# A change to a kernel

A Trainium2 kernel in Tile for eight cores. Each change is traced through the code before it is run; then its result is given, and at the end why.

## The inputs

From the reference program:

~~~python
kernel_name = 'mk_prb_d1_jaxref_r4_88d2cc'
~~~

The reference program's inputs, by name, type and shape, before any split over the cores:

~~~text
L0_attn_x: bfloat16 [16, 512, 256]
L0_attn_Wq: bfloat16 [256, 256]
L0_attn_Wk: bfloat16 [256, 256]
L0_attn_Wv: bfloat16 [256, 256]
L0_attn_Wo: bfloat16 [256, 256]
L0_attn_qn_w: bfloat16 [16]
L0_attn_kn_w: bfloat16 [16]
L0_ffn_centroids: bfloat16 [8, 256]
L0_ffn_ln_g: bfloat16 [256]
L0_ffn_ln_b: bfloat16 [256]
L0_ffn_w1: bfloat16 [8, 256, 1024]
L0_ffn_b1: bfloat16 [8, 1024]
L0_ffn_w2: bfloat16 [8, 1024, 256]
L0_ffn_b2: bfloat16 [8, 256]
~~~

## The kernel

This version passes the check below. Parts that the changes do not touch are left out, as marked.

~~~python
import numpy as np
from statistics import NormalDist
import concourse.bass as bass
import concourse.tile as tile
from concourse import mybir
F32 = mybir.dt.float32
BF16 = mybir.dt.bfloat16
I32 = mybir.dt.int32
ALU = mybir.AluOpType
ACT = mybir.ActivationFunctionType
AX = mybir.AxisListType
GROUPS = [list(range(8))]
SH8 = ("core_a", "core_b", "hbm")
ZS = 33.0
ROUNDS = 3
NS = 24
HALFWIN = 16.0
def input_shard_spec():
    return {
        "L0_ffn_w1": (SH8, None, None),
        "L0_ffn_b1": (SH8, None),
        "L0_ffn_w2": (SH8, None, None),
        "L0_ffn_b2": (SH8, None),
    }
def kernel(tc, ins, outs):
    nc = tc.nc
    with nc.allow_non_contiguous_dma("small parameter loads"):
        _body(tc, nc, ins, outs)
def _body(tc, nc, ins, outs):
    out = outs[0]
    x2 = ins["L0_attn_x"][:, :, :].rearrange("b n d -> (b n) d")
    pid = nc.partition_id()
    V, S, G, T = nc.vector, nc.scalar, nc.gpsimd, nc.tensor
# ... lines 34 to 38 left out
    cols = np.stack([par == 0, par == 1, ar(128)], 1).astype(float)
# ... lines 40 to 45 left out
    half = HALFWIN / dens
    def row(v):
        return np.broadcast_to(np.asarray(v, float).reshape(-1), (128, np.size(v)))
    parts = [("ident", ident), ("ones", ones), ("tri", tri), ("cols", cols), ("hsel", hsel_c), ("hexp", hexp_c), ("ions", row(ar(NS))),
# ... lines 50 to 62 left out
    sc_all = nc.dram_tensor("sc_all", [8, 8, 1024], F32)
    h_all = nc.dram_tensor("h_all", [2, 8, 128, 1024], BF16)
    slot_d = nc.dram_tensor("slot_d", [8448, 1], I32)
    ktok_d = nc.dram_tensor("ktok_d", [8192, 8], F32)
    from contextlib import ExitStack
    with ExitStack() as es:
        P = es.enter_context(tc.sbuf_pool(name="P", bufs=1))
        W = es.enter_context(tc.sbuf_pool(name="W", bufs=2))
# ... lines 71 to 74 left out
        def ptile(shape, dt, name):
            return P.tile(shape, dt, name=name)
        def gps(shape, dt, name):
            return ps_g.tile(shape, dt, name=name, tag="g")
        def cps(shape, dt, name):
            return ps_c.tile(shape, dt, name=name, tag="c")
        def aps_(shape, dt, name):
            return ps_s.tile(shape, dt, name=name, tag="sp")
        WT = {}
        def wtr(n):
            WT[n] = ptile([128, 2, 256], BF16, "T" + n)
            wps = aps_([128, 2, 256], BF16, "wps")
            for a in range(2):
                for k in range(2):
                    T.transpose(wps[:, k, a * 128:(a + 1) * 128], wraw[n][:, a, k * 128:(k + 1) * 128], idb[:])
            V.tensor_copy(out=WT[n][:], in_=wps[:])
        qkf = ptile([128, 2], F32, "qkf")
        qw = ptile([128, 1], F32, "qw")
        hsel = ptile([128, 32], BF16, "hsel")
        hexp = ptile([128, 128], BF16, "hexp")
        qh = ptile([128, 2, 1024], BF16, "qh")
        kh = ptile([128, 2, 2, 1024], BF16, "kh")
        def prologue(b):
            bs = slice(b * 512, b * 512 + 512)
            def evac(out, in_):
                if b == 0:
                    S.activation(out=out, in_=in_, func=ACT.Copy)
                else:
                    V.tensor_copy(out=out, in_=in_)
            for j in range(b * 4, b * 4 + 4):
                V.tensor_scalar(out=xn[:, j, :], in0=xo[:, j, :], scalar1=mean[:, j:j + 1], scalar2=rr[:, 0, j:j + 1], op0=ALU.subtract, op1=ALU.mult)
            xps = aps_([128, 4, 2, 128], BF16, "xps2")
            for j in range(4):
                for k in range(2):
                    T.transpose(xps[:, j, k, :], xn[:, b * 4 + j, k * 128:(k + 1) * 128], idb[:])
            evac(xT[:, b * 4:b * 4 + 4], xps[:])
            yield
            qk = W.tile([128, 4, 512], BF16, name="qk", bufs=1)
            sq = W.tile([128, 4, 512], BF16, name="sq", bufs=1)
            for ni, n in enumerate(["Wk", "Wq"]):
                qps = aps_([128, 2, 512], F32, "qps")
                for dt in range(2):
                    for k in range(2):
                        T.matmul(qps[:, dt, :], lhsT=WT[n][:, k, dt * 128:(dt + 1) * 128], rhs=xT[:, b * 4:b * 4 + 4, k, :], start=(k == 0), stop=(k == 1))
                evac(qk[:, ni * 2:ni * 2 + 2, :], qps[:])
                V.tensor_tensor(out=sq[:, ni * 2:ni * 2 + 2, :], in0=qk[:, ni * 2:ni * 2 + 2, :], in1=qk[:, ni * 2:ni * 2 + 2, :], op=ALU.mult)
                yield
            msp = aps_([128, 512], F32, "msp")
            for i in range(4):
                T.matmul(msp[32 * i:32 * i + 32, :], lhsT=hsel[:], rhs=sq[:, i, :], start=True, stop=True)
            rl = W.tile([128, 512], F32, name="rl", bufs=1)
            S.activation(out=rl[:], in_=msp[:], func=ACT.Ln, bias=epsr[:])
            rsq = W.tile([128, 512], BF16, name="rsq", bufs=1)
            S.activation(out=rsq[:], in_=rl[:], func=ACT.Exp, scale=-0.5)
            yield
            for dt in range(2):
                for ni in range(2):
                    i = ni * 2 + dt
                    rp = aps_([128, 512], F32, "rp")
                    T.matmul(rp[:], lhsT=hexp[32 * i:32 * i + 32, :], rhs=rsq[32 * i:32 * i + 32, :], start=True, stop=True)
                    if ni == 1:
                        V.scalar_tensor_tensor(out=qh[:, dt, bs], in0=rp[:], scalar=qw[:], in1=qk[:, i, :], op0=ALU.mult, op1=ALU.mult)
                    else:
                        for pr in range(2):
                            V.scalar_tensor_tensor(out=kh[:, dt, pr, bs], in0=rp[:], scalar=C("cols")[:, pr:pr + 1], in1=qk[:, i, :], op0=ALU.mult, op1=ALU.mult)
                yield
            for j in range(b * 4, b * 4 + 4):
                vps = aps_([128, 256], F32, "vps")
                for k in range(2):
                    T.matmul(vps[:], lhsT=xT[:, j, k, :], rhs=WT["Wv"][:, k, :], start=(k == 0), stop=(k == 1))
                V.tensor_copy(out=va[:, j, :, 0:16], in_=vps[:].rearrange("p (h d) -> p h d", d=16))
                if j % 2:
                    yield
        def pro0():
            wtr("Wk")
            wtr("Wq")
            V.tensor_copy(out=qkf[:], in_=qk16[:])
            V.tensor_scalar(out=qw[:], in0=qkf[:, 0:1], scalar1=qkf[:, 1:2], scalar2=0.25, op0=ALU.mult, op1=ALU.mult)
            G.tensor_copy(out=hsel[:], in_=C("hsel"))
            G.tensor_copy(out=hexp[:], in_=C("hexp"))
            pg = prologue(0)
            for step in range(5):
                next(pg)
            wtr("Wv")
            for _ in pg:
                pass
            wtr("Wo")
        S.preload_act_table_set("natural_log_exp_and_others")
        cen = ptile([8, 256], BF16, "cen")
        nc.scalar.dma_start(out=cen[:], in_=ins["L0_ffn_centroids"][:, :])
        g8 = ptile([8, 256], BF16, "g8")
        nc.scalar.dma_start(out=g8[:], in_=ins["L0_ffn_ln_g"][:].partition_broadcast(8))
        xo = ptile([128, 8, 256], BF16, "xo")
        xv = x2[bass.ds(pid * 1024, 1024), :].rearrange("(b p j) d -> b p j d", p=128, j=4)
        nc.sync.dma_start(out=xo[:, 0:4], in_=xv[0])
        nc.sync.dma_start(out=xo[:, 4:8], in_=xv[1])
        cst = ptile([128, o], F32, "cst")
        nc.scalar.dma_start(out=cst[:], in_=pack_d[:, :])
        def C(n):
            return cst[:, offs[n][0]:offs[n][1]]
        wraw = {}
# ... lines 176 to 178 left out
        qk16 = ptile([128, 2], BF16, "qk16")
# ... lines 180 to 187 left out
        G.tensor_scalar(out=idb[:], in0=iod[:], scalar1=0.0, scalar2=None, op0=ALU.is_equal)
# ... lines 189 to 194 left out
        G.tensor_copy(out=io256b[:], in_=io256[:])
        va = ptile([128, 8, 16, 17], BF16, "va")
        G.memset(va[:], 1.0)
        xT = ptile([128, 8, 2, 128], BF16, "xT")
        xn = ptile([128, 8, 256], BF16, "xn")
        st = ptile([128, 8, 6], F32, "st")
        mv = ptile([128, 8, 2], F32, "mv")
        mean = mv[:, :, 0]
        rr = ptile([128, 4, 8], F32, "rr")
# ... lines 204 to 207 left out
        RE = {mybir.EngineType.PE, mybir.EngineType.DVE, mybir.EngineType.Activation}
        with tc.manual_schedule(engines=RE):
            def xtr(h):
                xps = ps_s.tile([128, 4, 2, 128], BF16, name="xps", tag="sp")
                for j in range(4):
                    for k in range(2):
                        T.transpose(xps[:, j, k, :], xo[:, h * 4 + j, k * 128:(k + 1) * 128], idb[:])
                S.activation(out=xT[:, h * 4:h * 4 + 4], in_=xps[:], func=ACT.Copy)
            def stats(h):
                js = slice(h * 4, h * 4 + 4)
                for j in range(h * 4, h * 4 + 4):
                    V.bn_stats(out=st[:, j, :], in_=xo[:, j, :])
                for j in range(h * 4, h * 4 + 4):
                    V.bn_aggr(out=mv[:, j, :], in_=st[:, j, :])
                S.activation(out=rr[:, 2, js], in_=mv[:, js, 1], func=ACT.Ln, scale=1.0 + 1e-5, bias=eps10[:])
                S.activation(out=rr[:, 1, js], in_=rr[:, 2, js], func=ACT.Exp, scale=-0.5)
            def r1(h):
                js = slice(h * 4, h * 4 + 4)
                S.activation(out=rr[:, 3, js], in_=mv[:, js, 1], func=ACT.Ln, bias=eps5[:])
                S.activation(out=rr[:, 0, js], in_=rr[:, 3, js], func=ACT.Exp, scale=-0.5)
            cg = ptile([8, 256], F32, "cg")
            csum = ptile([8, 2], F32, "csum")
            V.scalar_tensor_tensor(out=cg[:], in0=cen[:], scalar=1.0, in1=g8[:], op0=ALU.mult, op1=ALU.mult, accum_out=csum[:, 0:1])
            V.tensor_scalar(out=csum[:, 0:1], in0=csum[:, 0:1], scalar1=-1.0 / 256, scalar2=None, op0=ALU.mult)
            V.tensor_scalar(out=cg[:], in0=cg[:], scalar1=csum[:, 0:1], scalar2=None, op0=ALU.add)
            c3 = ptile([8, 3, 256], BF16, "c3")
            cjunk = ptile([8, 256], F32, "cjunk")
# ... lines 235 to 241 left out
            cinv = ptile([8, 1], F32, "cinv")
            S.activation(out=cinv[:], in_=csum[:, 1:2], func=ACT.Ln)
            S.activation(out=cinv[:], in_=cinv[:], func=ACT.Exp, scale=-0.5)
            cT_ps = gps([128, 2, 3, 8], BF16, "cT_ps")
            for k in range(2):
# ... lines 247 to 249 left out
            V.tensor_copy(out=cT[:], in_=cT_ps[:])
            xtr(0)
            stats(0)
            xtr(1)
            stats(1)
            for h in range(2):
                js = slice(h * 4, h * 4 + 4)
                for j in range(h * 4, h * 4 + 4):
                    for k in range(2):
                        T.matmul(sps[:, j, :], lhsT=xT[:, j, k, :], rhs=cT[:, k].rearrange("p a b -> p (a b)"), start=(k == 0), stop=(k == 1))
                V.tensor_reduce(out=key[:, js], in_=sps[:, js].rearrange("p j (s e) -> p j e s", s=3), axis=AX.X, op=ALU.add)
                V.tensor_tensor(out=key[:, js], in0=key[:, js], in1=rr[:, 1, js].unsqueeze(2).to_broadcast([128, 4, 8]), op=ALU.mult)
                kps = gps([8, 512], F32, "kps")
                for j in range(4):
                    T.transpose(kps[:, j * 128:(j + 1) * 128], key[:, h * 4 + j, :], C("ident"))
                kdst = kT[:, h * 512:h * 512 + 512].rearrange("e (p j) -> e j p", j=4)
                ksrc = kps[:].rearrange("e (j p) -> e j p", j=4)
                if h == 0:
                    S.activation(out=kdst, in_=ksrc, func=ACT.Copy, scale=cinv[:], bias=0.5)
                else:
                    V.tensor_scalar(out=kdst, in0=ksrc, scalar1=cinv[:], scalar2=0.5, op0=ALU.mult, op1=ALU.add)
            r1(0)
            r1(1)
            with tc.collective(replica_groups=GROUPS, shared_outs=[sc_all[:, :, :]], sems=1) as cc:
                (recv,) = cc.sems
                inc = cc.remote_dma_broadcast_einops(sc_all[:, :, :], kT[:], remote_sem=recv, repeat="R p f -> S R p f")
                cc.wait_inc(recv, inc, acquire=[sc_all[:, :, :]])
            K = ptile([128, 8, 64], F32, "K")
            for r in range(8):
                eng = nc.sync if r % 2 == 0 else nc.gpsimd
                nc.sync.dma_start(out=K[r * 16:(r + 1) * 16], in_=sc_all[r].rearrange("e (n c) -> n e c", c=64))
            pro0()
        trib = ptile([128, 128], BF16, "trib")
        G.tensor_copy(out=trib[:], in_=C("tri"))
        onesb = ptile([128, 128], BF16, "onesb")
# ... lines 285 to 287 left out
        lnb = ptile([128, 2], BF16, "lnb")
        nc.sync.dma_start(out=lng[:], in_=ins["L0_ffn_ln_g"][:].rearrange("(k p) -> p k", p=128))
        nc.sync.dma_start(out=lnb[:], in_=ins["L0_ffn_ln_b"][:].rearrange("(k p) -> p k", p=128))
        b1 = ptile([128, 8], BF16, "b1")
        nc.sync.dma_start(out=b1[:], in_=ins["L0_ffn_b1"][0, :].rearrange("(k p) -> p k", p=128))
# ... lines 293 to 301 left out
        def unit(b, dt, pr):
            if b not in ons:
                ons[b] = W.tile([128, 4, 256], BF16, name="on")
            on = ons[b]
            oacc = ps_o.tile([128, 4, 4, 17], F32, name="oacc")
            pts = {}
            for kt in range(4):
                for gg in range(2):
                    sp = ps_s.tile([128, 2, 512], F32, name="sp", tag="sp")
                    for g2 in range(2):
                        g = gg * 2 + g2
                        T.matmul(sp[:, g2, :], lhsT=kh[32 * g:32 * g + 32, dt, pr, b * 512 + kt * 128:b * 512 + (kt + 1) * 128], rhs=qh[32 * g:32 * g + 32, dt, b * 512:b * 512 + 512], start=True, stop=True)
                    pt = W.tile([128, 2, 512], BF16, name="pt", bufs=10)
                    S.activation(out=pt[:], in_=sp[:], func=ACT.Exp)
                    pts[kt, gg] = pt
                    yield
            for g in range(4):
                h = dt * 8 + 2 * g + pr
                for qt in range(4):
                    for kt in range(4):
                        T.matmul(oacc[:, qt, g, :], lhsT=pts[kt, g // 2][:, g % 2, qt * 128:(qt + 1) * 128], rhs=va[:, b * 4 + kt, h, :], start=(kt == 0), stop=(kt == 3))
            rc = W.tile([128, 4, 4], F32, name="rc")
            V.reciprocal(out=rc[:], in_=oacc[:, :, :, 16])
            V.tensor_tensor(out=on[:].rearrange("p q (d g r e) -> p q d g r e", d=2, g=4, r=2)[:, :, dt, :, pr, :], in0=oacc[:, :, :, 0:16], in1=rc[:].unsqueeze(3).to_broadcast([128, 4, 4, 16]), op=ALU.mult)
        def epilogue(b):
            for qt in range(4):
                j = b * 4 + qt
                tps = aps_([128, 2, 128], BF16, "tps")
                for k in range(2):
                    T.transpose(tps[:, k, :], ons[b][:, qt, k * 128:(k + 1) * 128], idb[:])
                oT = W.tile([128, 2, 128], BF16, name="oT")
                V.tensor_copy(out=oT[:], in_=tps[:])
                aps = aps_([128, 256], F32, "aps")
                for k in range(2):
                    T.matmul(aps[:], lhsT=oT[:, k, :], rhs=WT["Wo"][:, k, :], start=(k == 0), stop=(k == 1))
                V.tensor_tensor(out=xx[:, j, :], in0=aps[:], in1=xx[:, j, :], op=ALU.add)
        def chain():
            ka = ptile([128, 64, 8], F32, "ka")
            G.tensor_copy(out=ka[:], in_=K[:].rearrange("p e c -> p c e"))
            nc.sync.dma_start(out=ktok_d[:, :].rearrange("(p c) e -> p c e", p=128), in_=ka[:])
            D = ptile([128, 16, 64], F32, "D")
            G.memset(D[:, 0, :], 1.0)
            G.memset(D[:, 15, :], 0.0)
            cD = ptile([128, 16], F32, "cD")
            G.memset(cD[:, 0:1], 64.0)
            G.memset(cD[:, 15:16], 0.0)
            zero = ptile([128, 512], F32, "zero")
            G.memset(zero[:], 0.0)
            th = ptile([128, 7], F32, "th0t")
            V.tensor_copy(out=th[:], in_=C("th0"))
            lohi = ptile([128, 7, 2], F32, "lohi")
            upd = C("upd").rearrange("p (a e) -> p a e", a=2)
            for rnd in range(ROUNDS):
                cnt = W.tile([128, 8], F32, name="cnt")
                G.memset(cnt[:, 0:1], 64.0)
                prev = D[:, 0, :]
                for e in range(7):
                    al = W.tile([128, 64], F32, name="al", bufs=3)
                    V.scalar_tensor_tensor(out=al[:], in0=K[:, e, :], scalar=th[:, e:e + 1], in1=prev, op0=ALU.is_lt, op1=ALU.mult, accum_out=cnt[:, e + 1:e + 2])
                    prev = al[:]
                sc2 = W.tile([128, 2, 7], F32, name="sc2")
                V.tensor_tensor(out=sc2[:, 0, :], in0=cnt[:, 0:7], in1=upd[:, 0, :], op=ALU.mult)
                V.tensor_tensor(out=sc2[:, 1, :], in0=cnt[:, 1:8], in1=upd[:, 1, :], op=ALU.mult)
                tp = cps([128, 7], F32, "tp")
                T.matmul(tp[:], lhsT=C("ident"), rhs=th[:], start=True, stop=False)
                T.matmul(tp[:], lhsT=C("ones"), rhs=sc2[:, 0, :], start=False, stop=False)
                T.matmul(tp[:], lhsT=C("ones"), rhs=sc2[:, 1, :], start=False, stop=True)
                if rnd < ROUNDS - 1:
                    th = W.tile([128, 7], F32, name="th")
                    V.tensor_copy(out=th[:], in_=tp[:])
                else:
                    V.tensor_tensor(out=lohi[:], in0=tp[:].unsqueeze(2).to_broadcast([128, 7, 2]), in1=C("win").rearrange("p (e a) -> p e a", a=2), op=ALU.add)
            for e in range(7):
                V.scalar_tensor_tensor(out=D[:, 2 * e + 1, :], in0=K[:, e, :], scalar=lohi[:, e, 1:2], in1=D[:, 2 * e, :], op0=ALU.is_le, op1=ALU.mult, accum_out=cD[:, 2 * e + 1:2 * e + 2])
                V.scalar_tensor_tensor(out=D[:, 2 * e + 2, :], in0=K[:, e, :], scalar=lohi[:, e, 0:1], in1=D[:, 2 * e + 1, :], op0=ALU.is_lt, op1=ALU.mult, accum_out=cD[:, 2 * e + 2:2 * e + 3])
            vp = V.partition_id()
            Df = D[:].rearrange("p (e a) c -> p e a c", a=2)
            cDf = cD[:].rearrange("p (e a) -> p e a", a=2)
            own = ptile([128, 64], F32, "own")
            V.tensor_tensor(out=own[:], in0=Df[:, bass.ds(vp, 1), 0, :].squeeze(1), in1=Df[:, bass.ds(vp, 1), 1, :].squeeze(1), op=ALU.subtract)
            rows = ptile([128, 8], F32, "rows")
            V.tensor_tensor(out=rows[:], in0=cDf[:, :, 0], in1=cDf[:, :, 1], op=ALU.subtract)
            offp = cps([128, 24], F32, "offp")
            T.matmul(offp[:, 0:8], lhsT=C("tri"), rhs=rows[:], start=True, stop=True)
            T.matmul(offp[:, 8:16], lhsT=C("ones"), rhs=rows[:], start=True, stop=True)
            offs_t = ptile([128, 16], F32, "offs_t")
            V.tensor_copy(out=offs_t[:], in_=offp[:, 0:16])
            oo = ptile([128, 2], F32, "oo")
# ... lines 390 to 392 left out
            for k in range(NS // 8):
                V.max(out=mo[:, 8 * k:8 * k + 8], in_=own[:])
                if k < NS // 8 - 1:
                    own2 = W.tile([128, 64], F32, name="own2")
# ... lines 397 to 412 left out
            V.tensor_tensor(out=oh8[:], in0=hif[:].unsqueeze(2).to_broadcast([128, NS, 8]), in1=C("iota8h").unsqueeze(1).to_broadcast([128, NS, 8]), op=ALU.is_equal)
            rhs = ptile([128, NS, 16], BF16, "rhs")
            V.tensor_scalar(out=rhs[:, :, 0:8], in0=oh8[:], scalar1=C("cols")[:, 2:3], scalar2=None, op0=ALU.mult)
# ... lines 416 to 427 left out
            U = ptile([128, 7, 64], F32, "U")
# ... lines 429 to 442 left out
            V.tensor_copy(out=pl[:, :, 0], in_=C("cols")[:, 2:3].to_broadcast([128, 8]))
# ... lines 444 to 467 left out
                V.tensor_scalar(out=sp1[:], in0=C("cols")[:, 2:3], scalar1=1.0 / 8192, scalar2=1.0 + t / 64.0, op0=ALU.mult, op1=ALU.add)
                V.scalar_tensor_tensor(out=cdst[:, t:t + 1], in0=cdst[:, t:t + 1], scalar=sp1[:], in1=cidf[:, t:t + 1], op0=ALU.mult, op1=ALU.add)
            cdi = ptile([128, 2], I32, "cdi")
# ... lines 471 to 475 left out
            for e in range(7):
# ... lines 477 to 479 left out
                GT = W.tile([128, 2, 256], BF16, name="GT", bufs=3)
# ... lines 481 to 487 left out
            sel = ptile([128, 2, 8], BF16, "sel")
# ... lines 489 to 496 left out
            pre = ptile([128, 3, 8], F32, "pre")
# ... lines 498 to 502 left out
            for t in range(2):
                oh7 = W.tile([128, 128], BF16, name="oh7")
                V.tensor_scalar(out=oh7[:], in0=io256b[:, 0:128], scalar1=l1[:, t:t + 1], scalar2=None, op0=ALU.is_equal)
                T.matmul(lcp[:], lhsT=oh7[:], rhs=pcb[:, t, :], start=(t == 0), stop=(t == 1))
            lcs = ptile([128, 2], F32, "lcs")
# ... lines 508 to 510 left out
            V.tensor_tensor(out=tok7[:], in0=tok7[:], in1=tokf[:, 7:8], op=ALU.add)
            tok7i = ptile([128, 1], I32, "tok7i")
            V.tensor_copy(out=tok7i[:], in_=tok7[:])
            M = ptile([128, 8, 64], F32, "M")
            V.tensor_tensor(out=M[:], in0=D[:, 0:16:2, :], in1=D[:, 1:16:2, :], op=ALU.subtract)
            sc = ptile([128, 8, 64], F32, "sc")
            V.tensor_tensor_scan(out=sc[:].rearrange("p e c -> p (e c)"), data0=M[:].rearrange("p e c -> p (e c)"), data1=zero[:], initial=-1.0, op0=ALU.add, op1=ALU.add)
            base = ptile([128, 8], F32, "base")
            V.scalar_tensor_tensor(out=base[:], in0=C("iota8h"), scalar=8.0, in1=offs_t[:, 0:8], op0=ALU.mult, op1=ALU.add)
            V.scalar_tensor_tensor(out=base[:, 1:8], in0=sc[:, 0:7, 63], scalar=-1.0, in1=base[:, 1:8], op0=ALU.mult, op1=ALU.add)
            V.tensor_scalar(out=base[:, 1:8], in0=base[:, 1:8], scalar1=-1.0, scalar2=None, op0=ALU.add)
            V.tensor_tensor(out=sc[:], in0=sc[:], in1=base[:].unsqueeze(2).to_broadcast([128, 8, 64]), op=ALU.add)
            V.tensor_tensor(out=sc[:], in0=sc[:], in1=M[:], op=ALU.mult)
            slot = ptile([128, 64], F32, "slot")
            V.tensor_reduce(out=slot[:], in_=sc[:].rearrange("p e c -> p c e"), axis=AX.X, op=ALU.add)
            sloti = ptile([128, 64], I32, "sloti")
            V.tensor_copy(out=sloti[:], in_=slot[:])
            ri = ptile([128, 4, 64], I32, "ri")
            V.tensor_scalar(out=ri[:, 0, :], in0=sloti[:], scalar1=127, scalar2=2, op0=ALU.bitwise_and, op1=ALU.logical_shift_left)
            V.tensor_scalar(out=ri[:, 1, :], in0=sloti[:], scalar1=7, scalar2=3, op0=ALU.logical_shift_right, op1=ALU.bitwise_and)
            V.tensor_scalar(out=ri[:, 2, :], in0=sloti[:], scalar1=512, scalar2=3, op0=ALU.bitwise_and, op1=ALU.logical_shift_left)
            V.tensor_scalar(out=ri[:, 3, :], in0=sloti[:], scalar1=10, scalar2=9, op0=ALU.logical_shift_right, op1=ALU.logical_shift_left)
            V.tensor_tensor(out=ri[:, 0:2, :], in0=ri[:, 0:2, :], in1=ri[:, 2:4, :], op=ALU.bitwise_or)
            V.tensor_tensor(out=ri[:, 0, :], in0=ri[:, 0, :], in1=ri[:, 1, :], op=ALU.bitwise_or)
            nc.sync.dma_start(out=slot_d[0:8192, 0].rearrange("(p c) -> p c", p=128), in_=ri[:, 0, :])
            bc = ptile([128, 8], F32, "bc")
            V.scalar_tensor_tensor(out=bc[:], in0=offs_t[:, 8:16], scalar=4.0, in1=C("crow"), op0=ALU.mult, op1=ALU.add)
            crow = ptile([128, 2, 8], F32, "crow")
            V.scalar_tensor_tensor(out=crow[:], in0=pre[:, 0:2, :], scalar=4.0, in1=bc[:].unsqueeze(1).to_broadcast([128, 2, 8]), op0=ALU.mult, op1=ALU.add)
            V.tensor_tensor(out=crow[:], in0=crow[:], in1=sel[:], op=ALU.mult)
            crf = ptile([128, 2], F32, "crf")
            V.tensor_reduce(out=crf[:], in_=crow[:], axis=AX.X, op=ALU.add)
            cri = ptile([128, 2], I32, "cri")
            V.tensor_copy(out=cri[:], in_=crf[:])
            for t in range(2):
                G.indirect_dma_start(out=slot_d[:, :], out_offset=bass.IndirectOffsetOnAxis(ap=cdi[:, t:t + 1], axis=0), in_=cri[:, t:t + 1], in_offset=None)
            ridx = ptile([128, 8], I32, "ridx")
            nc.sync.dma_start(out=ridx[:].rearrange("p (b j) -> p b j", j=4), in_=slot_d[bass.ds(pid * 1024, 1024), 0].rearrange("(b p j) -> p b j", p=128, j=4))
            lngf = ptile([128, 2], F32, "lngf")
            lnbf = ptile([128, 2], F32, "lnbf")
            b1f = ptile([128, 8], F32, "b1f")
# ... lines 552 to 562 left out
            for i in range(8):
                ix = toki[:, i:i + 1] if i < 7 else tok7i[:]
                G.indirect_dma_start(out=xg[:, i, :], out_offset=None, in_=x2, in_offset=bass.IndirectOffsetOnAxis(ap=ix, axis=0))
            def prep(i0, i1):
                n = i1 - i0
                for i in range(i0, i1):
                    V.bn_stats(out=st2[:, i, :], in_=xg[:, i, :])
                    V.bn_aggr(out=mv2[:, i, :], in_=st2[:, i, :])
                vv = rr2[:, 1, i0:i1]
                V.tensor_scalar(out=vv, in0=mv2[:, i0:i1, 1], scalar1=1.0 + 1e-5, scalar2=1e-10, op0=ALU.mult, op1=ALU.add)
                yi = W.tile([128, 4], I32, name="yi")
                V.tensor_scalar(out=yi[:, 0:n], in0=vv.bitcast(I32), scalar1=1, scalar2=None, op0=ALU.logical_shift_right)
                V.tensor_scalar(out=yi[:, 0:n], in0=yi[:, 0:n], scalar1=-1.0, scalar2=float(0x5F3759DF), op0=ALU.mult, op1=ALU.add)
                y = yi[:].bitcast(F32)[:, 0:n]
                for step in range(3):
                    yt = W.tile([128, 4], F32, name="yt")
                    V.tensor_tensor(out=yt[:, 0:n], in0=y, in1=y, op=ALU.mult)
                    V.tensor_tensor(out=yt[:, 0:n], in0=yt[:, 0:n], in1=vv, op=ALU.mult)
                    V.tensor_scalar(out=yt[:, 0:n], in0=yt[:, 0:n], scalar1=-0.5, scalar2=1.5, op0=ALU.mult, op1=ALU.add)
                    y2 = rr2[:, 0, i0:i1] if step == 2 else W.tile([128, 4], F32, name="y2")[:, 0:n]
                    V.tensor_tensor(out=y2, in0=yt[:, 0:n], in1=y, op=ALU.mult)
                    y = y2
                for i in range(i0, i1):
                    V.tensor_scalar(out=hn[:, i, :], in0=xg[:, i, :], scalar1=mv2[:, i, 0:1], scalar2=rr2[:, 0, i:i + 1], op0=ALU.subtract, op1=ALU.mult)
                for k in range(2):
                    hps = gps([128, n, 128], BF16, "hps")
                    for i in range(i0, i1):
                        T.transpose(hps[:, i - i0, :], hn[:, i, k * 128:(k + 1) * 128], idb[:])
                    V.tensor_scalar(out=hinT[:, k, i0:i1], in0=hps[:], scalar1=lngf[:, k:k + 1], scalar2=lnbf[:, k:k + 1], op0=ALU.mult, op1=ALU.add)
            def ffn1(i0, i1):
                for f in range(8):
                    fps = gps([128, (i1 - i0) * 128], F32, "fps")
                    for k in range(2):
                        T.matmul(fps[:], lhsT=w1[:, k, f * 128:(f + 1) * 128], rhs=hinT[:, k, i0:i1, :].rearrange("p a b -> p (a b)"), start=(k == 0), stop=(k == 1))
                    S.activation(out=hT[:, f, i0 * 128:i1 * 128], in_=fps[:], func=ACT.Gelu_apprx_tanh, bias=b1f[:, f:f + 1])
            def ffn2(i0, i1):
                for i in range(i0, i1):
                    ops = gps([128, 256], F32, "ops")
                    for f in range(8):
                        T.matmul(ops[:], lhsT=hT[:, f, i * 128:(i + 1) * 128], rhs=w2[:, f, :], start=(f == 0), stop=(f == 7))
                    V.tensor_tensor(out=hrow[:, i, :], in0=ops[:], in1=b2[:], op=ALU.add)
            def ret():
                with tc.collective(replica_groups=GROUPS, shared_outs=[h_all[:, :, :, :]], sems=1) as cc:
                    (recv,) = cc.sems
                    inc = 0
                    for t in range(2):
                        inc += cc.remote_dma_broadcast_einops(h_all[t], hrow[:, t * 4:t * 4 + 4, :].rearrange("p j d -> p (j d)"), remote_sem=recv, repeat="R p f -> S R p f")
                    cc.wait_inc(recv, inc, acquire=[h_all[:, :, :, :]])
            prep(0, 4)
            prep(4, 7)
            prep(7, 8)
            FF.update(ffn1=ffn1, ffn2=ffn2, ret=ret, ridx=ridx)
        xx = ptile([128, 8, 256], F32, "xx")
        FF = {}
        with tc.high_priority():
            chain()
        with tc.manual_schedule(engines={mybir.EngineType.Activation}):
            def run(*u):
                for _ in unit(*u):
                    pass
            run(0, 0, 0)
            for j in range(4):
                G.tensor_tensor(out=xx[:, j, :], in0=xn[:, j, :], in1=xo[:, j, :], op=ALU.add)
            run(0, 0, 1)
            run(0, 1, 0)
            p1 = prologue(1)
            for _ in unit(0, 1, 1):
                next(p1, None)
            for _ in p1:
                pass
            for j in range(4, 8):
                G.tensor_tensor(out=xx[:, j, :], in0=xn[:, j, :], in1=xo[:, j, :], op=ALU.add)
            epilogue(0)
            with tc.high_priority():
                FF["ffn1"](0, 4)
                FF["ffn2"](0, 4)
            run(1, 0, 0)
            with tc.high_priority():
                FF["ffn1"](4, 7)
                FF["ffn1"](7, 8)
                FF["ffn2"](4, 8)
                FF["ret"]()
            run(1, 0, 1)
            run(1, 1, 0)
            run(1, 1, 1)
            epilogue(1)
        ridx = FF["ridx"]
        hb = ptile([128, 8, 256], BF16, "hb")
        fo = hb
        every = [ptile([128, 8, 1024], BF16, f"every{b}") for b in range(2)]
        o2 = out[:, :, :].rearrange("b n d -> (b n) d").rearrange("(r b p j) d -> b p r (j d)", b=2, p=128, j=4)
        for j in range(8):
            G.indirect_dma_start(out=hb[:, j, :], out_offset=None, in_=h_all[:, :, :, :].rearrange("g r p (j d) -> (g r p j) d", d=256), in_offset=bass.IndirectOffsetOnAxis(ap=ridx[:, j:j + 1], axis=0))
            V.tensor_tensor(out=fo[:, j, :], in0=xx[:, j, :], in1=hb[:, j, :], op=ALU.add)
        for b in range(2):
# ... lines 658 to 665 left out
~~~

## The check

Each version is built for the chip and then run in the instruction-level simulator with its race detector on. The run must end, and the outputs must be finite and agree with the reference within bounds. A version can fail by a data race, a semaphore race, a deadlock, NaN or inf, wrong values, a read of memory that it has not written, or a refusal by the build. The simulator fills memory that was never written with NaN and refuses most reads of bytes that still belong to an earlier tile. Tile gives a tile its slot at its first write; tiles of one tag take their slots in the order in which the code first writes them, while other ready work may be reordered; a deadlock over slots is found when the kernel is built.

## Change 1, to the kernel above

~~~diff
--- before.py
+++ after.py
@@ -90,24 +90,21 @@
             V.tensor_copy(out=WT[n][:], in_=wps[:])
         qkf = ptile([128, 2], F32, "qkf")
         qw = ptile([128, 1], F32, "qw")
+        mq = ptile([128, 2], F32, "mq")
         hsel = ptile([128, 32], BF16, "hsel")
         hexp = ptile([128, 128], BF16, "hexp")
         qh = ptile([128, 2, 1024], BF16, "qh")
         kh = ptile([128, 2, 2, 1024], BF16, "kh")
         def prologue(b):
             bs = slice(b * 512, b * 512 + 512)
-            def evac(out, in_):
-                if b == 0:
-                    S.activation(out=out, in_=in_, func=ACT.Copy)
-                else:
-                    V.tensor_copy(out=out, in_=in_)
-            for j in range(b * 4, b * 4 + 4):
-                V.tensor_scalar(out=xn[:, j, :], in0=xo[:, j, :], scalar1=mean[:, j:j + 1], scalar2=rr[:, 0, j:j + 1], op0=ALU.subtract, op1=ALU.mult)
             xps = aps_([128, 4, 2, 128], BF16, "xps2")
             for j in range(4):
                 for k in range(2):
                     T.transpose(xps[:, j, k, :], xn[:, b * 4 + j, k * 128:(k + 1) * 128], idb[:])
-            evac(xT[:, b * 4:b * 4 + 4], xps[:])
+            if b == 0:
+                S.activation(out=xT[:, b * 4:b * 4 + 4], in_=xps[:], func=ACT.Copy)
+            else:
+                V.tensor_copy(out=xT[:, b * 4:b * 4 + 4], in_=xps[:])
             yield
             qk = W.tile([128, 4, 512], BF16, name="qk", bufs=1)
             sq = W.tile([128, 4, 512], BF16, name="sq", bufs=1)
@@ -116,8 +113,8 @@
                 for dt in range(2):
                     for k in range(2):
                         T.matmul(qps[:, dt, :], lhsT=WT[n][:, k, dt * 128:(dt + 1) * 128], rhs=xT[:, b * 4:b * 4 + 4, k, :], start=(k == 0), stop=(k == 1))
-                evac(qk[:, ni * 2:ni * 2 + 2, :], qps[:])
-                V.tensor_tensor(out=sq[:, ni * 2:ni * 2 + 2, :], in0=qk[:, ni * 2:ni * 2 + 2, :], in1=qk[:, ni * 2:ni * 2 + 2, :], op=ALU.mult)
+                S.activation(out=qk[:, ni * 2:ni * 2 + 2, :], in_=qps[:], func=ACT.Copy)
+                (V if b == 0 else G).tensor_tensor(out=sq[:, ni * 2:ni * 2 + 2, :], in0=qk[:, ni * 2:ni * 2 + 2, :], in1=qk[:, ni * 2:ni * 2 + 2, :], op=ALU.mult)
                 yield
             msp = aps_([128, 512], F32, "msp")
             for i in range(4):
@@ -127,38 +124,29 @@
             rsq = W.tile([128, 512], BF16, name="rsq", bufs=1)
             S.activation(out=rsq[:], in_=rl[:], func=ACT.Exp, scale=-0.5)
             yield
-            for dt in range(2):
-                for ni in range(2):
+            rs = W.tile([128, 4, 512], BF16, name="rs", bufs=1)
+            for ni in range(2):
+                rp = aps_([128, 2, 512], F32, "rp")
+                for dt in range(2):
                     i = ni * 2 + dt
-                    rp = aps_([128, 512], F32, "rp")
-                    T.matmul(rp[:], lhsT=hexp[32 * i:32 * i + 32, :], rhs=rsq[32 * i:32 * i + 32, :], start=True, stop=True)
-                    if ni == 1:
-                        V.scalar_tensor_tensor(out=qh[:, dt, bs], in0=rp[:], scalar=qw[:], in1=qk[:, i, :], op0=ALU.mult, op1=ALU.mult)
-                    else:
-                        for pr in range(2):
-                            V.scalar_tensor_tensor(out=kh[:, dt, pr, bs], in0=rp[:], scalar=C("cols")[:, pr:pr + 1], in1=qk[:, i, :], op0=ALU.mult, op1=ALU.mult)
+                    T.matmul(rp[:, dt, :], lhsT=hexp[32 * i:32 * i + 32, :], rhs=rsq[32 * i:32 * i + 32, :], start=True, stop=True)
+                S.activation(out=rs[:, ni * 2:ni * 2 + 2, :], in_=rp[:], func=ACT.Copy)
+                if ni == 0:
+                    kn = W.tile([128, 2, 512], BF16, name="kn", bufs=1)
+                    V.tensor_tensor(out=kn[:], in0=qk[:, 0:2, :], in1=rs[:, 0:2, :], op=ALU.mult)
+                    for pr in range(2):
+                        V.tensor_scalar(out=kh[:, :, pr, bs], in0=kn[:], scalar1=mq[:, pr:pr + 1], scalar2=None, op0=ALU.mult)
+                else:
+                    V.tensor_tensor(out=qh[:, :, bs], in0=qk[:, 2:4, :], in1=rs[:, 2:4, :], op=ALU.mult)
                 yield
-            for j in range(b * 4, b * 4 + 4):
-                vps = aps_([128, 256], F32, "vps")
-                for k in range(2):
-                    T.matmul(vps[:], lhsT=xT[:, j, k, :], rhs=WT["Wv"][:, k, :], start=(k == 0), stop=(k == 1))
-                V.tensor_copy(out=va[:, j, :, 0:16], in_=vps[:].rearrange("p (h d) -> p h d", d=16))
-                if j % 2:
-                    yield
-        def pro0():
-            wtr("Wk")
-            wtr("Wq")
-            V.tensor_copy(out=qkf[:], in_=qk16[:])
-            V.tensor_scalar(out=qw[:], in0=qkf[:, 0:1], scalar1=qkf[:, 1:2], scalar2=0.25, op0=ALU.mult, op1=ALU.mult)
-            G.tensor_copy(out=hsel[:], in_=C("hsel"))
-            G.tensor_copy(out=hexp[:], in_=C("hexp"))
-            pg = prologue(0)
-            for step in range(5):
-                next(pg)
-            wtr("Wv")
-            for _ in pg:
-                pass
-            wtr("Wo")
+        def values(b):
+            for j in range(b * 4, b * 4 + 4, 2):
+                vps = aps_([128, 2, 256], F32, "vps")
+                for i in range(2):
+                    for k in range(2):
+                        T.matmul(vps[:, i, :], lhsT=xT[:, j + i, k, :], rhs=WT["Wv"][:, k, :], start=(k == 0), stop=(k == 1))
+                V.tensor_copy(out=va[:, j:j + 2, :, 0:16], in_=vps[:].rearrange("p j (h d) -> p j h d", d=16))
+                yield
         S.preload_act_table_set("natural_log_exp_and_others")
         cen = ptile([8, 256], BF16, "cen")
         nc.scalar.dma_start(out=cen[:], in_=ins["L0_ffn_centroids"][:, :])
@@ -221,6 +209,9 @@
                     V.bn_aggr(out=mv[:, j, :], in_=st[:, j, :])
                 S.activation(out=rr[:, 2, js], in_=mv[:, js, 1], func=ACT.Ln, scale=1.0 + 1e-5, bias=eps10[:])
                 S.activation(out=rr[:, 1, js], in_=rr[:, 2, js], func=ACT.Exp, scale=-0.5)
+            def xnorm(b):
+                for j in range(b * 4, b * 4 + 4):
+                    V.tensor_scalar(out=xn[:, j, :], in0=xo[:, j, :], scalar1=mean[:, j:j + 1], scalar2=rr[:, 0, j:j + 1], op0=ALU.subtract, op1=ALU.mult)
             def r1(h):
                 js = slice(h * 4, h * 4 + 4)
                 S.activation(out=rr[:, 3, js], in_=mv[:, js, 1], func=ACT.Ln, bias=eps5[:])
@@ -250,6 +241,7 @@
             V.tensor_copy(out=cT[:], in_=cT_ps[:])
             xtr(0)
             stats(0)
+            r1(0)
             xtr(1)
             stats(1)
             for h in range(2):
@@ -259,16 +251,20 @@
                         T.matmul(sps[:, j, :], lhsT=xT[:, j, k, :], rhs=cT[:, k].rearrange("p a b -> p (a b)"), start=(k == 0), stop=(k == 1))
                 V.tensor_reduce(out=key[:, js], in_=sps[:, js].rearrange("p j (s e) -> p j e s", s=3), axis=AX.X, op=ALU.add)
                 V.tensor_tensor(out=key[:, js], in0=key[:, js], in1=rr[:, 1, js].unsqueeze(2).to_broadcast([128, 4, 8]), op=ALU.mult)
+                if h == 0:
+                    xnorm(0)
                 kps = gps([8, 512], F32, "kps")
                 for j in range(4):
                     T.transpose(kps[:, j * 128:(j + 1) * 128], key[:, h * 4 + j, :], C("ident"))
+                if h == 1:
+                    wtr("Wk")
+                    wtr("Wq")
                 kdst = kT[:, h * 512:h * 512 + 512].rearrange("e (p j) -> e j p", j=4)
                 ksrc = kps[:].rearrange("e (j p) -> e j p", j=4)
                 if h == 0:
                     S.activation(out=kdst, in_=ksrc, func=ACT.Copy, scale=cinv[:], bias=0.5)
                 else:
                     V.tensor_scalar(out=kdst, in0=ksrc, scalar1=cinv[:], scalar2=0.5, op0=ALU.mult, op1=ALU.add)
-            r1(0)
             r1(1)
             with tc.collective(replica_groups=GROUPS, shared_outs=[sc_all[:, :, :]], sems=1) as cc:
                 (recv,) = cc.sems
@@ -276,9 +272,7 @@
                 cc.wait_inc(recv, inc, acquire=[sc_all[:, :, :]])
             K = ptile([128, 8, 64], F32, "K")
             for r in range(8):
-                eng = nc.sync if r % 2 == 0 else nc.gpsimd
                 nc.sync.dma_start(out=K[r * 16:(r + 1) * 16], in_=sc_all[r].rearrange("e (n c) -> n e c", c=64))
-            pro0()
         trib = ptile([128, 128], BF16, "trib")
         G.tensor_copy(out=trib[:], in_=C("tri"))
         onesb = ptile([128, 128], BF16, "onesb")
@@ -335,7 +329,7 @@
                 for k in range(2):
                     T.matmul(aps[:], lhsT=oT[:, k, :], rhs=WT["Wo"][:, k, :], start=(k == 0), stop=(k == 1))
                 V.tensor_tensor(out=xx[:, j, :], in0=aps[:], in1=xx[:, j, :], op=ALU.add)
-        def chain():
+        def rounds(fill, K):
             ka = ptile([128, 64, 8], F32, "ka")
             G.tensor_copy(out=ka[:], in_=K[:].rearrange("p e c -> p c e"))
             nc.sync.dma_start(out=ktok_d[:, :].rearrange("(p c) e -> p c e", p=128), in_=ka[:])
@@ -366,6 +360,7 @@
                 T.matmul(tp[:], lhsT=C("ident"), rhs=th[:], start=True, stop=False)
                 T.matmul(tp[:], lhsT=C("ones"), rhs=sc2[:, 0, :], start=False, stop=False)
                 T.matmul(tp[:], lhsT=C("ones"), rhs=sc2[:, 1, :], start=False, stop=True)
+                fill(rnd)
                 if rnd < ROUNDS - 1:
                     th = W.tile([128, 7], F32, name="th")
                     V.tensor_copy(out=th[:], in_=tp[:])
@@ -374,6 +369,8 @@
             for e in range(7):
                 V.scalar_tensor_tensor(out=D[:, 2 * e + 1, :], in0=K[:, e, :], scalar=lohi[:, e, 1:2], in1=D[:, 2 * e, :], op0=ALU.is_le, op1=ALU.mult, accum_out=cD[:, 2 * e + 1:2 * e + 2])
                 V.scalar_tensor_tensor(out=D[:, 2 * e + 2, :], in0=K[:, e, :], scalar=lohi[:, e, 0:1], in1=D[:, 2 * e + 1, :], op0=ALU.is_lt, op1=ALU.mult, accum_out=cD[:, 2 * e + 2:2 * e + 3])
+            return D, cD, lohi, K, zero
+        def chain(D, cD, lohi, K, zero):
             vp = V.partition_id()
             Df = D[:].rearrange("p (e a) c -> p e a c", a=2)
             cDf = cD[:].rearrange("p (e a) -> p e a", a=2)
@@ -511,41 +508,6 @@
             V.tensor_tensor(out=tok7[:], in0=tok7[:], in1=tokf[:, 7:8], op=ALU.add)
             tok7i = ptile([128, 1], I32, "tok7i")
             V.tensor_copy(out=tok7i[:], in_=tok7[:])
-            M = ptile([128, 8, 64], F32, "M")
-            V.tensor_tensor(out=M[:], in0=D[:, 0:16:2, :], in1=D[:, 1:16:2, :], op=ALU.subtract)
-            sc = ptile([128, 8, 64], F32, "sc")
-            V.tensor_tensor_scan(out=sc[:].rearrange("p e c -> p (e c)"), data0=M[:].rearrange("p e c -> p (e c)"), data1=zero[:], initial=-1.0, op0=ALU.add, op1=ALU.add)
-            base = ptile([128, 8], F32, "base")
-            V.scalar_tensor_tensor(out=base[:], in0=C("iota8h"), scalar=8.0, in1=offs_t[:, 0:8], op0=ALU.mult, op1=ALU.add)
-            V.scalar_tensor_tensor(out=base[:, 1:8], in0=sc[:, 0:7, 63], scalar=-1.0, in1=base[:, 1:8], op0=ALU.mult, op1=ALU.add)
-            V.tensor_scalar(out=base[:, 1:8], in0=base[:, 1:8], scalar1=-1.0, scalar2=None, op0=ALU.add)
-            V.tensor_tensor(out=sc[:], in0=sc[:], in1=base[:].unsqueeze(2).to_broadcast([128, 8, 64]), op=ALU.add)
-            V.tensor_tensor(out=sc[:], in0=sc[:], in1=M[:], op=ALU.mult)
-            slot = ptile([128, 64], F32, "slot")
-            V.tensor_reduce(out=slot[:], in_=sc[:].rearrange("p e c -> p c e"), axis=AX.X, op=ALU.add)
-            sloti = ptile([128, 64], I32, "sloti")
-            V.tensor_copy(out=sloti[:], in_=slot[:])
-            ri = ptile([128, 4, 64], I32, "ri")
-            V.tensor_scalar(out=ri[:, 0, :], in0=sloti[:], scalar1=127, scalar2=2, op0=ALU.bitwise_and, op1=ALU.logical_shift_left)
-            V.tensor_scalar(out=ri[:, 1, :], in0=sloti[:], scalar1=7, scalar2=3, op0=ALU.logical_shift_right, op1=ALU.bitwise_and)
-            V.tensor_scalar(out=ri[:, 2, :], in0=sloti[:], scalar1=512, scalar2=3, op0=ALU.bitwise_and, op1=ALU.logical_shift_left)
-            V.tensor_scalar(out=ri[:, 3, :], in0=sloti[:], scalar1=10, scalar2=9, op0=ALU.logical_shift_right, op1=ALU.logical_shift_left)
-            V.tensor_tensor(out=ri[:, 0:2, :], in0=ri[:, 0:2, :], in1=ri[:, 2:4, :], op=ALU.bitwise_or)
-            V.tensor_tensor(out=ri[:, 0, :], in0=ri[:, 0, :], in1=ri[:, 1, :], op=ALU.bitwise_or)
-            nc.sync.dma_start(out=slot_d[0:8192, 0].rearrange("(p c) -> p c", p=128), in_=ri[:, 0, :])
-            bc = ptile([128, 8], F32, "bc")
-            V.scalar_tensor_tensor(out=bc[:], in0=offs_t[:, 8:16], scalar=4.0, in1=C("crow"), op0=ALU.mult, op1=ALU.add)
-            crow = ptile([128, 2, 8], F32, "crow")
-            V.scalar_tensor_tensor(out=crow[:], in0=pre[:, 0:2, :], scalar=4.0, in1=bc[:].unsqueeze(1).to_broadcast([128, 2, 8]), op0=ALU.mult, op1=ALU.add)
-            V.tensor_tensor(out=crow[:], in0=crow[:], in1=sel[:], op=ALU.mult)
-            crf = ptile([128, 2], F32, "crf")
-            V.tensor_reduce(out=crf[:], in_=crow[:], axis=AX.X, op=ALU.add)
-            cri = ptile([128, 2], I32, "cri")
-            V.tensor_copy(out=cri[:], in_=crf[:])
-            for t in range(2):
-                G.indirect_dma_start(out=slot_d[:, :], out_offset=bass.IndirectOffsetOnAxis(ap=cdi[:, t:t + 1], axis=0), in_=cri[:, t:t + 1], in_offset=None)
-            ridx = ptile([128, 8], I32, "ridx")
-            nc.sync.dma_start(out=ridx[:].rearrange("p (b j) -> p b j", j=4), in_=slot_d[bass.ds(pid * 1024, 1024), 0].rearrange("(b p j) -> p b j", p=128, j=4))
             lngf = ptile([128, 2], F32, "lngf")
             lnbf = ptile([128, 2], F32, "lnbf")
             b1f = ptile([128, 8], F32, "b1f")
@@ -563,6 +525,41 @@
             for i in range(8):
                 ix = toki[:, i:i + 1] if i < 7 else tok7i[:]
                 G.indirect_dma_start(out=xg[:, i, :], out_offset=None, in_=x2, in_offset=bass.IndirectOffsetOnAxis(ap=ix, axis=0))
+            M = ptile([128, 8, 64], F32, "M")
+            G.tensor_tensor(out=M[:], in0=D[:, 0:16:2, :], in1=D[:, 1:16:2, :], op=ALU.subtract)
+            sc = ptile([128, 8, 64], F32, "sc")
+            V.tensor_tensor_scan(out=sc[:].rearrange("p e c -> p (e c)"), data0=M[:].rearrange("p e c -> p (e c)"), data1=zero[:], initial=-1.0, op0=ALU.add, op1=ALU.add)
+            base = ptile([128, 8], F32, "base")
+            V.scalar_tensor_tensor(out=base[:], in0=C("iota8h"), scalar=8.0, in1=offs_t[:, 0:8], op0=ALU.mult, op1=ALU.add)
+            V.scalar_tensor_tensor(out=base[:, 1:8], in0=sc[:, 0:7, 63], scalar=-1.0, in1=base[:, 1:8], op0=ALU.mult, op1=ALU.add)
+            G.tensor_scalar(out=base[:, 1:8], in0=base[:, 1:8], scalar1=-1.0, scalar2=None, op0=ALU.add)
+            G.tensor_tensor(out=sc[:], in0=sc[:], in1=base[:].unsqueeze(2).to_broadcast([128, 8, 64]), op=ALU.add)
+            G.tensor_tensor(out=sc[:], in0=sc[:], in1=M[:], op=ALU.mult)
+            slot = ptile([128, 64], F32, "slot")
+            V.tensor_reduce(out=slot[:], in_=sc[:].rearrange("p e c -> p c e"), axis=AX.X, op=ALU.add)
+            sloti = ptile([128, 64], I32, "sloti")
+            G.tensor_copy(out=sloti[:], in_=slot[:])
+            ri = ptile([128, 4, 64], I32, "ri")
+            G.tensor_scalar(out=ri[:, 0, :], in0=sloti[:], scalar1=127, scalar2=2, op0=ALU.bitwise_and, op1=ALU.logical_shift_left)
+            G.tensor_scalar(out=ri[:, 1, :], in0=sloti[:], scalar1=7, scalar2=3, op0=ALU.logical_shift_right, op1=ALU.bitwise_and)
+            G.tensor_scalar(out=ri[:, 2, :], in0=sloti[:], scalar1=512, scalar2=3, op0=ALU.bitwise_and, op1=ALU.logical_shift_left)
+            G.tensor_scalar(out=ri[:, 3, :], in0=sloti[:], scalar1=10, scalar2=9, op0=ALU.logical_shift_right, op1=ALU.logical_shift_left)
+            G.tensor_tensor(out=ri[:, 0:2, :], in0=ri[:, 0:2, :], in1=ri[:, 2:4, :], op=ALU.bitwise_or)
+            G.tensor_tensor(out=ri[:, 0, :], in0=ri[:, 0, :], in1=ri[:, 1, :], op=ALU.bitwise_or)
+            nc.sync.dma_start(out=slot_d[0:8192, 0].rearrange("(p c) -> p c", p=128), in_=ri[:, 0, :])
+            bc = ptile([128, 8], F32, "bc")
+            V.scalar_tensor_tensor(out=bc[:], in0=offs_t[:, 8:16], scalar=4.0, in1=C("crow"), op0=ALU.mult, op1=ALU.add)
+            crow = ptile([128, 2, 8], F32, "crow")
+            V.scalar_tensor_tensor(out=crow[:], in0=pre[:, 0:2, :], scalar=4.0, in1=bc[:].unsqueeze(1).to_broadcast([128, 2, 8]), op0=ALU.mult, op1=ALU.add)
+            G.tensor_tensor(out=crow[:], in0=crow[:], in1=sel[:], op=ALU.mult)
+            crf = ptile([128, 2], F32, "crf")
+            V.tensor_reduce(out=crf[:], in_=crow[:], axis=AX.X, op=ALU.add)
+            cri = ptile([128, 2], I32, "cri")
+            G.tensor_copy(out=cri[:], in_=crf[:])
+            for t in range(2):
+                G.indirect_dma_start(out=slot_d[:, :], out_offset=bass.IndirectOffsetOnAxis(ap=cdi[:, t:t + 1], axis=0), in_=cri[:, t:t + 1], in_offset=None)
+            ridx = ptile([128, 8], I32, "ridx")
+            nc.sync.dma_start(out=ridx[:].rearrange("p (b j) -> p b j", j=4), in_=slot_d[bass.ds(pid * 1024, 1024), 0].rearrange("(b p j) -> p b j", p=128, j=4))
             def prep(i0, i1):
                 n = i1 - i0
                 for i in range(i0, i1):
@@ -614,25 +611,48 @@
             FF.update(ffn1=ffn1, ffn2=ffn2, ret=ret, ridx=ridx)
         xx = ptile([128, 8, 256], F32, "xx")
         FF = {}
-        with tc.high_priority():
-            chain()
-        with tc.manual_schedule(engines={mybir.EngineType.Activation}):
-            def run(*u):
-                for _ in unit(*u):
-                    pass
-            run(0, 0, 0)
-            for j in range(4):
+        ACTE = mybir.EngineType.Activation
+        units = {}
+        def step(g, n=1):
+            for _ in range(n):
+                next(g, None)
+        def run(*u):
+            for _ in unit(*u):
+                pass
+        V.tensor_copy(out=qkf[:], in_=qk16[:])
+        V.tensor_scalar(out=qw[:], in0=qkf[:, 0:1], scalar1=qkf[:, 1:2], scalar2=0.25, op0=ALU.mult, op1=ALU.mult)
+        V.tensor_scalar(out=mq[:], in0=C("cols")[:, 0:2], scalar1=qw[:], scalar2=None, op0=ALU.mult)
+        G.tensor_copy(out=hsel[:], in_=C("hsel"))
+        G.tensor_copy(out=hexp[:], in_=C("hexp"))
+        with tc.manual_schedule(engines={ACTE}):
+            p0 = prologue(0)
+            step(p0, 9)
+            wtr("Wv")
+            v0 = values(0)
+            step(v0, 9)
+            for j in range(4, 8):
+                G.tensor_scalar(out=xn[:, j, :], in0=xo[:, j, :], scalar1=mean[:, j:j + 1], scalar2=rr[:, 0, j:j + 1], op0=ALU.subtract, op1=ALU.mult)
+            p1 = prologue(1)
+            def fill(rnd):
+                pass
+            with tc.high_priority():
+                D, cD, lohi, K, offs_z = rounds(fill, K)
+            with tc.high_priority():
+                chain(D, cD, lohi, K, offs_z)
+            u0 = unit(0, 0, 0)
+            step(u0, 9)
+            u1 = unit(0, 0, 1)
+            for _ in range(8):
+                step(u1)
+                step(p1)
+            step(u1)
+            v1 = values(1)
+            step(v1, 9)
+            for j in range(8):
                 G.tensor_tensor(out=xx[:, j, :], in0=xn[:, j, :], in1=xo[:, j, :], op=ALU.add)
-            run(0, 0, 1)
             run(0, 1, 0)
-            p1 = prologue(1)
-            for _ in unit(0, 1, 1):
-                next(p1, None)
-            for _ in p1:
-                pass
-            for j in range(4, 8):
-                G.tensor_tensor(out=xx[:, j, :], in0=xn[:, j, :], in1=xo[:, j, :], op=ALU.add)
-            epilogue(0)
+            wtr("Wo")
+            run(0, 1, 1)
             with tc.high_priority():
                 FF["ffn1"](0, 4)
                 FF["ffn2"](0, 4)
@@ -642,6 +662,7 @@
                 FF["ffn1"](7, 8)
                 FF["ffn2"](4, 8)
                 FF["ret"]()
+            epilogue(0)
             run(1, 0, 1)
             run(1, 1, 0)
             run(1, 1, 1)
~~~

### Trace

1. The diff, hunk by hunk.
 - New `mq` [128,2] F32. `prologue` loses its xn loop; `qk` is always evacuated by ScalarE; `sq` for b=1 goes to GpSimd.
 - `rp` becomes [128,2,512] F32 (two banks, tag "sp"). New `rs` [128,4,512] BF16 and `kn` [128,2,512] BF16. `kh` and `qh` come from new formulas.
 - `values(b)` with `vps` [128,2,256] F32 replaces the va part; `pro0` goes.
 - `xnorm` and `wtr("Wk")`/`wtr("Wq")` enter the key loop, and `r1(0)` moves ahead of it.
 - `chain` is split into `rounds` and `chain`. The slot block moves after the xg gathers, partly onto GpSimd.
 - The tail is reordered inside the Activation manual block.

2. Algebra of q and k. Before: qh = rp·qw·q and kh = rp·cols[pr]·k. After: `mq` = cols[:,0:2]·qw, kn = k·rs, kh = kn·mq[pr], qh = q·rs. Each dot product carries qw once, so it has the same value. `cols` has three columns, so 0:2 are the two parities and `[:, 2:3]` remains the index. The new rounding is `kn` in BF16; the operands were already BF16 (`rsq`, `qk`, `kh`), so the extra error is of the same order. No change of value beyond rounding.

3. Indices. For ni=0, dt=0,1 gives i=0,1, reading `hexp`/`rsq` rows 0 and 32, and `rs[:,0:2]` with `qk[:,0:2]`. For ni=1, i=2,3, rows 64 and 96, with `rs[:,2:4]`. `Wk` is the first n, so qk 0:2 is K: `kn` uses 0:2 and `qh` uses 2:4. `kh[:, :, pr, bs]` is [128,2,512], matching `kn`.

4. Could the two `rp` matmuls collide? Their row tiles differ (0 and 32), and the Trainium skill's PSUM page forbids different row tiles in one bank at once. `rp[:, dt, :]` is 512·4 = 2048 bytes, one whole bank each, so the two never share one. The next `rp` gets a slot after the `S.activation` into `rs` has released the old one, or a different slot.

5. `vps`: 2·256·4 = 2048 bytes, one bank holding two groups. Order: i=0 k=0 start, k=1 stop; then i=1 k=0 start clears the bits, k=1 stop. Group 0 is complete before the second start, and only bits are cleared, not data. The copy reads all 512 columns after both. The view "p j h d" is [128,2,16,16], as is `va[:, j:j+2, :, 0:16]`. Harmless.

6. Who writes each moved read? `xn[:,0:4]`: `xnorm(0)` at h==0. Its `rr[:,0,0:4]` comes from `r1(0)`, now after `stats(0)`, whose bn_aggr writes mv 0:4. `xn[:,4:8]`: GpSimd `tensor_scalar` after `step(v0, 9)`; `rr[:,0,4:8]` comes from `r1(1)`. It precedes `p1`'s first step and the `xx` loop in the code. `hsel`, `hexp`, `qw` and `mq` are written before `step(p0, 9)`. `WT["Wk"]` and `WT["Wq"]` are written at h==1; `Wv` before `values(0)`; `Wo` before `epilogue(0)`.

7. Does `xT` get overwritten too early? `xtr` puts raw x there for the key matmuls; `p0` overwrites 0:4 after the key loop, and `p1` overwrites 4:8. `values(1)` reads 4:8 after `p1` has ended. Tile tracks these as write-after-read dependencies.

8. Generator counts. `prologue` yields 1+2+1+2 = 6, so `step(p0, 9)` ends it. `values` yields 2; 9 steps end it. `unit` yields 8; `step(u0, 9)` runs the trailing matmuls and division. In the loop `u1` makes its 8 yields and `p1` ends on trip 7; one more `step(u1)` finishes `u1`. Thus `kh`/`qh` for b=1 and va 4:8 are complete before `run(1,0,0)`.

9. Slots and cycles under manual order. `pt` has 10 bufs: u0 takes 8, u1's first two take the rest, and its third waits for u0's output matmuls, which need only u0's pts and va 0:4, coded before u1. `qk`, `sq`, `rl`, `rsq`, `rs`, `kn` have one buffer; `p1`'s reuse waits for `p0`'s readers, all earlier. Tag "sp" is first written in code order, which agrees with ScalarE's order. In the manual key loop `wps` on "sp" needs only `wraw`, `idb` and a released slot; the kps held meanwhile is on tag "g". `r1(0)` on ScalarE waits for `stats(0)` on VectorE, which needs only xo. No cycle among printed lines.

10. Does placing `rounds`/`chain` in the Activation block stall ScalarE? Their printed lines have no `S.` op outside the `ffn1` definition, called later. Tag "g" order: `hps` in prep, then `fps`, `ops`, as earlier. `epilogue(0)` moves after `FF["ret"]()`; it needs `ons[0]`, and "on" has 2 bufs by the pool default, so `ons[1]` does not evict it.

11. Names. `rounds` returns `D, cD, lohi, K, zero`, and `chain` receives the same five. Printed `chain` lines use D, cD, zero; `upd`, `th`, `ka` appear only in `rounds`. The omitted lines of `chain` cannot be checked for `th` or `upd`.

12. The moved block. `sel`, `pre`, `cdi`, `offs_t` are written before it; its `ridx` is read only in `FF.update` and after. `slot_d`: sync store, two scatters, then the sync read, in the same order, with Tile semaphores through the DRAM tensor. In-place GpSimd updates of `base` and `sc` alternate with VectorE readers, ordered by Tile. All are in SBUF, so the PSUM ban on GpSimd is not touched; `sq` for b=1 reads `qk` in SBUF too.

13. Are the GpSimd ops legal? `G.tensor_scalar(... bitwise_and, op1=logical_shift_left)` on I32 and `G.tensor_tensor(... bitwise_or)` are new on that engine; the printed GpSimd ops before were arithmetic, compare, copy and memset. The Trainium skill describes raw-bit mode for VectorE and, for GpSimd, native 32-bit integer add with the ordinary elementwise path in fp32. It does not say whether GpSimd takes bitwise or shift operators. If the engine does not, the build would refuse these lines. This is not closed by a printed line.

14. Space: `rs` adds 4 KiB, `kn` 2 KiB and `mq` 8 bytes per partition; the total cannot be formed with tiles left out.

15. Weighing. Data flow, slots and values close on the printed lines. The riskiest new access is the GpSimd-written `xn[:,4:8]` read by `p1`, closed by its writes coded before `p1 = prologue(1)`. The leading remaining fault is a build refusal at the six GpSimd bitwise/shift lines, met before any run; SBUF space is a lesser one. No stated rule forbids those lines, so the forecast leans to a pass, with a refusal as the main alternative.

Verdict before the run: it passes the check (chance of passing: 57 in 100).

### Result

The version was refused by the build.

~~~text
AssertionError: tensor_scalar on nc.gpsimd: op0=bitwise_and and op1=logical_shift_left must each be one of bypass, add, subtract, mult, max, min, is_equal, is_gt, is_ge, is_le, is_lt, the Pool engine's TENSOR_SCALAR op set (neuron-cc: NCC_IXCG966 "Instruction engine check failed (Pool)"; a bit-vector op pair is a Vector-engine-only form there, NCC_IBIR766). not_equal and the bit-vector ops run on nc.vector.tensor_scalar; divide, pow, mod and abs_max on neither engine's tensor_scalar
~~~

## Trying a fix

Step 13 found this fault. The refused pair `bitwise_and`, `logical_shift_left` is first met at `G.tensor_scalar(out=ri[:, 0, :]`, with 127 and 2. The message sends bit-vector ops to `nc.vector`; all six `ri` bit lines need it, including both `bitwise_or` lines.

~~~diff
--- before.py
+++ after.py
@@ -541,10 +541,10 @@
             G.tensor_copy(out=sloti[:], in_=slot[:])
             ri = ptile([128, 4, 64], I32, "ri")
-            G.tensor_scalar(out=ri[:, 0, :], in0=sloti[:], scalar1=127, scalar2=2, op0=ALU.bitwise_and, op1=ALU.logical_shift_left)
-            G.tensor_scalar(out=ri[:, 1, :], in0=sloti[:], scalar1=7, scalar2=3, op0=ALU.logical_shift_right, op1=ALU.bitwise_and)
-            G.tensor_scalar(out=ri[:, 2, :], in0=sloti[:], scalar1=512, scalar2=3, op0=ALU.bitwise_and, op1=ALU.logical_shift_left)
-            G.tensor_scalar(out=ri[:, 3, :], in0=sloti[:], scalar1=10, scalar2=9, op0=ALU.logical_shift_right, op1=ALU.logical_shift_left)
-            G.tensor_tensor(out=ri[:, 0:2, :], in0=ri[:, 0:2, :], in1=ri[:, 2:4, :], op=ALU.bitwise_or)
-            G.tensor_tensor(out=ri[:, 0, :], in0=ri[:, 0, :], in1=ri[:, 1, :], op=ALU.bitwise_or)
+            V.tensor_scalar(out=ri[:, 0, :], in0=sloti[:], scalar1=127, scalar2=2, op0=ALU.bitwise_and, op1=ALU.logical_shift_left)
+            V.tensor_scalar(out=ri[:, 1, :], in0=sloti[:], scalar1=7, scalar2=3, op0=ALU.logical_shift_right, op1=ALU.bitwise_and)
+            V.tensor_scalar(out=ri[:, 2, :], in0=sloti[:], scalar1=512, scalar2=3, op0=ALU.bitwise_and, op1=ALU.logical_shift_left)
+            V.tensor_scalar(out=ri[:, 3, :], in0=sloti[:], scalar1=10, scalar2=9, op0=ALU.logical_shift_right, op1=ALU.logical_shift_left)
+            V.tensor_tensor(out=ri[:, 0:2, :], in0=ri[:, 0:2, :], in1=ri[:, 2:4, :], op=ALU.bitwise_or)
+            V.tensor_tensor(out=ri[:, 0, :], in0=ri[:, 0, :], in1=ri[:, 1, :], op=ALU.bitwise_or)
             nc.sync.dma_start(out=slot_d[0:8192, 0].rearrange("(p c) -> p c", p=128), in_=ri[:, 0, :])
             bc = ptile([128, 8], F32, "bc")
~~~

The six lines return to the engine on which the passing kernel ran them, with the same operands; Tile orders `sloti` from GpSimd to VectorE and `ri` to the store. The arithmetic of the block stays on GpSimd, within the listed operators. No tile grows. The refusal may have hidden a later fault: the SBUF total with `rs` and `kn`, or a slot cycle under the new ScalarE order. Neither shows on printed lines, so a pass is likelier. Chance of passing: 77 in 100.

The patched version was refused by the build.

~~~text
ValueError: Not enough space for pool "W" with 47.3125 kb per partition, max_allocated=0 in MemoryType.SB. There was 42.03125 kb per partition left
Pool allocated at kernel.py:70
~~~

### A second try, on top of the first

The first fault is gone; a second one that the refusal hid now shows. Pool "W" asks for 47.3125 kb per partition and 42.03125 are left, so 5.28125 are missing. Change 1 adds two tiles to W: `rs`, 4·512·2 bytes or 4 KiB, and `kn`, 2·512·2 or 2 KiB. Without those 6 KiB W needs 41.3125. Step 14 counted them without a total. A repair has to drop both and keep the new formulas. `sq` has the shape and dtype of `rs`, and its last readers, the `msp` matmuls, come before `rp`, so `rs` can be `sq`; the K product can be written in place over its first half. Fewer `pt` buffers would also give room, but would change the attention's buffering.

~~~diff
--- before.py
+++ after.py
@@ -125,5 +125,5 @@
             S.activation(out=rsq[:], in_=rl[:], func=ACT.Exp, scale=-0.5)
             yield
-            rs = W.tile([128, 4, 512], BF16, name="rs", bufs=1)
+            rs = sq
             for ni in range(2):
                 rp = aps_([128, 2, 512], F32, "rp")
@@ -133,8 +133,7 @@
                 S.activation(out=rs[:, ni * 2:ni * 2 + 2, :], in_=rp[:], func=ACT.Copy)
                 if ni == 0:
-                    kn = W.tile([128, 2, 512], BF16, name="kn", bufs=1)
-                    V.tensor_tensor(out=kn[:], in0=qk[:, 0:2, :], in1=rs[:, 0:2, :], op=ALU.mult)
+                    V.tensor_tensor(out=rs[:, 0:2, :], in0=qk[:, 0:2, :], in1=rs[:, 0:2, :], op=ALU.mult)
                     for pr in range(2):
-                        V.tensor_scalar(out=kh[:, :, pr, bs], in0=kn[:], scalar1=mq[:, pr:pr + 1], scalar2=None, op0=ALU.mult)
+                        V.tensor_scalar(out=kh[:, :, pr, bs], in0=rs[:, 0:2, :], scalar1=mq[:, pr:pr + 1], scalar2=None, op0=ALU.mult)
                 else:
                     V.tensor_tensor(out=qh[:, :, bs], in0=qk[:, 2:4, :], in1=rs[:, 2:4, :], op=ALU.mult)
~~~

W falls to 41.3125 kb against 42.03125, a margin of 0.71875. The in-place product reads and writes each element at one address, and Tile orders the reuse of `sq` after the `msp` matmuls and before the GpSimd squares of `prologue(1)`. The rounding stays that of the change. What remains is a slot cycle under ScalarE's new order, or a fault in the left-out lines, neither met so far. Chance of passing: 80 in 100.

The patched version passed the check.

The run confirms that the two patches together pass the build and the check; the patched version was not run on a chip. The patch cures both faults. It gives up GpSimd for six `ri` lines and the separate buffers of `rs` and `kn`, so the next write of `sq` now waits for the `kh` and `qh` products too. The first try's "all six `ri` bit lines need it" is unproven for the two `bitwise_or` lines: the message speaks of `tensor_scalar`. The second try's "has to drop both" is too strong: a `pt` buffer is 2 KiB, so three fewer would by the same count also have given the missing 5.28125 KiB.

## Why change 1 failed

The rule comes from the first message: on Pool, both ops of a `tensor_scalar` must belong to a short list of arithmetic and comparison ops, and a bit-vector pair is a Vector-engine-only form. Four printed lines break it. Before the change they stood on `V`, which protected them. The two `G.tensor_tensor` lines lie outside the message's words, and no run tested them alone.

The other `tensor_scalar` lines that the change puts on GpSimd are within the list: `base[:, 1:8]` has only `op0=ALU.add`, and `xn[:, j, :]` has `op0=ALU.subtract, op1=ALU.mult`.

The second rule is that of space: each tag of a pool takes its buffers times its largest tile in every partition, and the pool must fit in what the pools before it leave. A tile that is dead in the program still holds its place under its own tag. Before the change neither `rs` nor `kn` existed, and W fitted with less than 1 KiB to spare.

On a chip. The build refuses this version, so no program exists and nothing reaches a chip.

The trace in hindsight. Step 13 reached the right lines and the right question, then left it open, and step 15 turned "No stated rule forbids those lines" into a lean towards a pass. That treats a rule not found as permission. The printed code gave a warning: before the change every printed bitwise or shift op stood on `V.`, while the printed GpSimd compute lines were `is_equal`, an add, copies and memsets. The Trainium skill's page on DVE scalar operands presents raw-bit mode as Vector-engine behaviour, and its GPSIMD page puts ordinary elementwise work in fp32, with a native 32-bit add as the exception. That should have raised the weight of a refusal.

Step 15 also counts six lines as one group: four are `tensor_scalar`, which the message covers, and two are `tensor_tensor`, which it does not.

Step 14 counted 4 KiB for `rs` and 2 KiB for `kn`, which is right, and rightly formed no total. The second run shows that space was a real fault behind the first, where step 15 called it "a lesser one". Six added KiB in a kernel whose margin is unknown deserved more weight, and the printed lines already offered a dead tile of the same shape.

To carry over. When a change moves a `tensor_scalar` from VectorE to GpSimd, check both op0 and op1 against the Pool engine's op set; one bitwise or shift op in either place is enough for a refusal, and such a line must stay on `nc.vector`. When it also adds tiles, add up their bytes per partition and look for a dead tile of the same shape, since one refusal can hide another.
